# A change to a kernel

A Trainium2 kernel in Tile. Each change is traced through the code before it is run; then its result is given, and at the end why.

## The inputs

The reference program's inputs, by name, type and shape:

~~~text
L0_attn_a_x: float32 [8, 512, 256]
L0_attn_a_Wq: float32 [256, 256]
L0_attn_a_bq: float32 [256]
L0_attn_a_Wk: float32 [256, 256]
L0_attn_a_bk: float32 [256]
L0_attn_a_Wv: float32 [256, 256]
L0_attn_a_bv: float32 [256]
L0_attn_a_Wo: float32 [256, 256]
L0_attn_a_bo: float32 [256]
L0_attn_b_scale1: float32 [256]
L0_attn_b_scale2: float32 [256]
L0_attn_b_wq: float32 [256, 256]
L0_attn_b_wk: float32 [256, 256]
L0_attn_b_wv: float32 [256, 256]
L0_attn_b_wg1: float32 [16, 256]
L0_attn_b_bg1: float32 [16]
L0_attn_b_wg2: float32 [256, 16]
L0_attn_b_bg2: float32 [256]
L0_attn_b_wog: float32 [256, 256]
L0_attn_b_bog: float32 [256]
L0_attn_b_wo: float32 [256, 256]
L0_attn_b_w_gate: float32 [1024, 256]
L0_attn_b_w_up: float32 [1024, 256]
L0_attn_b_w_down: float32 [256, 1024]
L0_ffn_router_w: float32 [16, 256]
L0_ffn_router_b: float32 [16]
L0_ffn_w1: float32 [1024, 256]
L0_ffn_b1: float32 [1024]
L0_ffn_w2: float32 [256, 1024]
L0_ffn_b2: float32 [256]
~~~

## The kernel

This version passes the check below. Parts that the changes do not touch are left out, as marked.

~~~python
import functools
import itertools
from contextlib import ExitStack
import concourse.bass as bass
import concourse.tile as tile
from concourse import mybir
from concourse.masks import make_block_diagonal, make_identity
from concourse._compat import with_exitstack
F32 = mybir.dt.float32
BF16 = mybir.dt.bfloat16
AF = mybir.ActivationFunctionType
ALU = mybir.AluOpType
AX = mybir.AxisListType
PSUM = bass.MemoryType.PSUM
P = 128
NB = 8
L = 512
D = 256
H = 16
DH = 16
NC2 = D // P
NG = 4
U = int(0.6 * L)
DFF = 1024
NF = DFF // P
NBLK = 16
TOPK = NBLK // 4
GATE_TEMP = 16.0
LN_EPS = 1e-5
RMS_EPS = 1e-6
REPL = -(2.0**127)
SENT = -(2.0**126)
MASKED = -1e38
@with_exitstack
def block_kernel(ctx: ExitStack, tc: tile.TileContext, t: dict, out: bass.AP):
    nc = tc.nc
    keep = ctx.enter_context(tc.tile_pool(name="keep", bufs=1))
    xres = keep.tile([P, NB, 4, D], F32, name="xres")
    x_in = t["L0_attn_a_x"].rearrange("b (k p) d -> p b k d", p=P)
    out_v = out.rearrange("b (k p) d -> p b k d", p=P)
    nc.sync.dma_start(out=xres[:, 0], in_=x_in[:, 0])
    ident = keep.tile([P, P], F32, name="ident")
    make_identity(nc, ident)
    eps = keep.tile([P, 1], F32, name="eps")
    nc.gpsimd.memset(eps, LN_EPS)
    def stats(pool, srcs, n, tag):
        st = pool.tile([P, n, 6], F32, tag=tag + "_st", name=tag + "_st")
        mv = pool.tile([P, n, 2], F32, tag=tag + "_mv", name=tag + "_mv")
        rs = pool.tile([P, n], F32, tag=tag + "_rs", name=tag + "_rs")
        for i, src in enumerate(srcs):
            nc.vector.bn_stats(st[:, i, :], src)
            nc.vector.bn_aggr(mv[:, i, :], st[:, i, :])
        nc.scalar.activation(rs, mv[:, :, 1], AF.Sqrt, bias=eps)
        nc.vector.reciprocal(rs, rs)
        return mv, rs
    def normalize(dst, src, mv, rs, i):
        nc.vector.tensor_scalar(
            dst, src, mv[:, i, 0:1], rs[:, i : i + 1], ALU.subtract, ALU.mult
        )
    def load_chunked(pool, name, src, eng):
        n = src.shape[0] // P
        w = pool.tile([P, n, src.shape[1]], F32, tag=name, name=name)
        eng.dma_start(out=w, in_=src.rearrange("(c p) m -> p c m", p=P))
        return w
    def load(pool, name, src, eng):
        w = pool.tile(list(src.shape), F32, tag=name, name=name)
        eng.dma_start(out=w, in_=src)
        return w
    def load_rows(pool, name, src, eng):
        n = src.shape[0]
        w = pool.tile([P, n], F32, tag=name, name=name)
        eng.dma_start(out=w, in_=src.partition_broadcast(P))
        return w
    share = ctx.enter_context(tc.tile_pool(name="share", bufs=1))
    with ExitStack() as outer:
        a_out = outer.enter_context(tc.tile_pool(name="a_out", bufs=1))
        ps_e = outer.enter_context(tc.tile_pool(name="a_e", bufs=3, space=PSUM))
        ps_m = outer.enter_context(tc.tile_pool(name="a_m", bufs=3, space=PSUM))
        ps_f = outer.enter_context(tc.tile_pool(name="a_f", bufs=1, space=PSUM))
        ps_acc = outer.enter_context(tc.tile_pool(name="a_acc", bufs=1, space=PSUM))
        def bank(name):
            return ps_e.tile([P, 512], F32, tag="e", name=name)
        def bank_m(name):
            return ps_m.tile([P, 512], F32, tag="m", name=name)
        def bank_f(name):
            return ps_f.tile([P, 512], F32, tag="f", name=name)
        def acc(name):
            return ps_acc.tile([P, 512], F32, tag="acc", name=name)
        outC = [
            share.tile([P, NC2, L], F32, tag="wide", name=f"outC{b}", bufs=8)
            for b in range(NB)
        ]
        den = a_out.tile([P, L], F32, name="den")
        neg = a_out.tile([P, L], F32, name="neg")
        mx = a_out.tile([P, 4, NB * H], F32, name="mx")
        work = a_out.tile([P, L + 8], F32, name="work")
        m8 = a_out.tile([P, 8], F32, name="m8")
        with ExitStack() as inner:
            a1 = inner.enter_context(tc.tile_pool(name="a1", bufs=1))
            a2 = inner.enter_context(tc.tile_pool(name="a2", bufs=2))
            def load_heads(name, src, eng):
                wp = load_chunked(a1, name + "_pad", src, eng)
                w = a1.tile([P, NC2, D], F32, name=name)
                nc.gpsimd.tensor_copy(
                    w.rearrange("p c (h d) -> p (c h) d", d=DH),
                    wp.rearrange("p c (h q) -> p (c h) q", q=32)[:, :, 0:DH],
                )
                return w
            def load_head_column(name, src, eng):
                w = a1.tile([P, NC2], F32, name=name)
                for h in range(H):
                    r = 16 * (h % 8)
                    eng.dma_start(
                        out=w[r : r + DH, h // 8 : h // 8 + 1],
                        in_=src[32 * (h % 4) : 32 * (h % 4) + DH, h // 4 : h // 4 + 1],
                    )
                return w
            wq = load_heads("wq", t["a_Wq_pad"], nc.scalar)
            wk = load_heads("wk", t["a_Wk_pad"], nc.scalar)
            wv = load_chunked(a1, "wv", t["L0_attn_a_Wv"], nc.scalar)
            bq = load_head_column("bq", t["a_bq_pad"], nc.sync)
            bk = load_head_column("bk", t["a_bk_pad"], nc.sync)
            bv = load_rows(a1, "bv", t["L0_attn_a_bv"], nc.scalar)
            bo = load_rows(a1, "bo", t["L0_attn_a_bo"], nc.scalar)
            for b in range(1, NB):
                nc.sync.dma_start(out=xres[:, b], in_=x_in[:, b])
            head_of = a1.tile([P, 4], F32, name="head_of")
            nc.gpsimd.memset(head_of, 1.0)
            nc.gpsimd.affine_select(
                out=head_of, in_=head_of, compare_op=ALU.is_ge, fill=0.0,
                base=0, pattern=[[-32, 4]], channel_multiplier=1,
            )
            nc.gpsimd.affine_select(
                out=head_of, in_=head_of, compare_op=ALU.is_ge, fill=0.0,
                base=DH - 1, pattern=[[32, 4]], channel_multiplier=-1,
            )
            own = a1.tile([P, 2], F32, name="own")
            one = a1.tile([P, 2], F32, name="one")
            kept = a1.tile([P, 2], F32, name="kept")
            nc.vector.tensor_reduce(own[:, 0:1], head_of, AX.X, ALU.add)
            nc.vector.tensor_scalar(own[:, 1:2], own[:, 0:1], -1.0, 1.0, ALU.mult, ALU.add)
            for e in range(2):
                nc.vector.tensor_reduce(
                    one[:, e : e + 1], ident[:, DH * (1 - e) :: 32], AX.X, ALU.add
                )
            nc.vector.tensor_scalar(kept, one, -1.0, 1.0, ALU.mult, ALU.add)
            vas = []
            for i in range(3):
                va = a1.tile([P, 4 * H // 2, 2, 32], F32, tag=f"va{i}", name=f"va{i}")
                nc.gpsimd.memset(va, 0.0)
                nc.gpsimd.memset(va[:, :, 0, DH : DH + 1], 1.0)
                nc.gpsimd.memset(va[:, :, 1, 0:1], 1.0)
                vas.append(va)
            ln = {}
            for b in range(2):
                mv, rs = stats(a1, [xres[:, b, k, :] for k in range(4)], 4, f"ln{b}")
                for k in range(4):
                    ln[b, k] = (mv[:, k, 0:1], rs[:, k : k + 1])
            def later_stats():
                n = 4 * (NB - 2)
                sm = a1.tile([P, n], F32, name="ln_sm")
                mean = a1.tile([P, n], F32, name="ln_mean")
                rs = a1.tile([P, n], F32, name="ln_rs")
                tiles = [(b, k) for b in range(2, NB) for k in range(4)]
                for i, (b, k) in enumerate(tiles):
                    junk = a2.tile([P, D], F32, tag="junk", name="junk")
                    nc.scalar.activation(
                        junk, xres[:, b, k, :], AF.Identity, accum_out=sm[:, i : i + 1]
                    )
                    if i % 4 == 3:
                        yield
                nc.gpsimd.tensor_scalar(sm, sm, -1.0 / D, None, ALU.mult)
                nc.gpsimd.tensor_scalar(mean, sm, -1.0, None, ALU.mult)
                for i, (b, k) in enumerate(tiles):
                    junk = a2.tile([P, D], F32, tag="junk", name="junk")
                    nc.scalar.activation(
                        junk, xres[:, b, k, :], AF.Square, bias=sm[:, i : i + 1],
                        accum_out=rs[:, i : i + 1],
                    )
                    if i % 4 == 3:
                        yield
                nc.scalar.activation(rs, rs, AF.Sqrt, bias=eps, scale=1.0 / D)
                nc.vector.reciprocal(rs, rs)
                for i, (b, k) in enumerate(tiles):
                    ln[b, k] = (mean[:, i : i + 1], rs[:, i : i + 1])
            fronts = {}
            def front(b, pick):
                xn = a2.tile([P, 4, D], F32, tag="xn", name=f"xn{b}", bufs=1)
                for k in range(4):
                    mean, rs = ln[b, k]
                    nc.vector.tensor_scalar(
                        xn[:, k, :], xres[:, b, k, :], mean, rs, ALU.subtract, ALU.mult
                    )
                nc.gpsimd.tensor_tensor(
                    xres[:, b], xres[:, b],
                    bo.unsqueeze(1).to_broadcast([P, 4, D]), ALU.add,
                )
                xnT = a2.tile([P, NC2, L], F32, tag="xnT", name=f"xnT{b}")
                xsum = a2.tile([P, NC2], F32, tag="xsum", name=f"xsum{b}")
                for c in range(NC2):
                    ps = pick(f"xnT_ps{b}")
                    for k in range(4):
                        nc.tensor.transpose(
                            ps[:, bass.ts(k, P)], xn[:, k, bass.ts(c, P)], ident
                        )
                    nc.scalar.activation(
                        xnT[:, c, :], ps, AF.Identity, accum_out=xsum[:, c : c + 1]
                    )
                    yield
                qs = [
                    a2.tile([P, NC2, L], F32, tag=f"q{e}", name=f"q{e}_{b}", bufs=3)
                    for e in range(2)
                ]
                ks = [
                    a2.tile([P, NC2, L], F32, tag=f"k{e}", name=f"k{e}_{b}", bufs=3)
                    for e in range(2)
                ]
                va = vas[b % 3]
                fronts[b] = (qs, ks, va)
                kb = a2.tile([P, 2, NC2], F32, tag="kb", name=f"kb{b}")
                def project(ps, w, m, c):
                    nc.tensor.matmul(
                        ps, w[:, c, bass.ts(m, P)], xnT[:, c, :],
                        start=(c == 0), stop=(c == NC2 - 1),
                    )
                for m in range(NC2):
                    ps = pick(f"q_ps{b}")
                    for c in range(NC2):
                        project(ps, wq, m, c)
                        if c == 0:
                            yield
                    for e in range(2):
                        nc.vector.tensor_scalar(
                            qs[e][:, m, :], ps, bq[:, m : m + 1], own[:, e : e + 1],
                            ALU.add, ALU.mult,
                        )
                    yield
                    if m == 0:
                        pm = pick(f"km_ps{b}")
                        for mm in range(NC2):
                            for c in range(NC2):
                                nc.tensor.matmul(
                                    pm[:, mm : mm + 1], wk[:, c, bass.ts(mm, P)],
                                    xsum[:, c : c + 1],
                                    start=(c == 0), stop=(c == NC2 - 1),
                                )
                        km = a2.tile([P, NC2], F32, tag="km", name=f"km{b}")
                        nc.vector.scalar_tensor_tensor(
                            km, pm[:, 0:NC2], 1.0 / L, bk, ALU.mult, ALU.add
                        )
                        nc.vector.tensor_tensor(km, bk, km, ALU.subtract)
                        for e in range(2):
                            nc.vector.tensor_scalar(
                                kb[:, e, :], km, kept[:, e : e + 1], one[:, e : e + 1],
                                ALU.mult, ALU.add,
                            )
                        yield
                    ps = pick(f"k_ps{b}")
                    for c in range(NC2):
                        project(ps, wk, m, c)
                        if c == 0:
                            yield
                    for e in range(2):
                        nc.scalar.activation(
                            ks[e][:, m, :], ps, AF.Identity,
                            bias=kb[:, e, m : m + 1], scale=kept[:, e : e + 1],
                        )
                    yield
                for kp in range(2):
                    ps = pick(f"v_ps{b}")
                    for i in range(2):
                        for c in range(NC2):
                            nc.tensor.matmul(
                                ps[:, bass.ts(i, D)],
                                xnT[:, c, bass.ts(2 * kp + i, P)],
                                wv[:, c, :],
                                start=(c == 0), stop=(c == NC2 - 1),
# ... lines 278 to 280 left out
                    for e in range(2):
                        nc.vector.tensor_tensor(
                            va[:, 16 * kp : 16 * kp + 16, e, DH * e : DH * e + DH].rearrange(
                                "p (k x) d -> p k x d", k=2
                            ),
                            ps.rearrange("p (k x e d) -> p k x e d", k=2, e=2, d=DH)[:, :, :, e, :],
                            bv.rearrange("p (x e d) -> p x e d", e=2, d=DH)[:, :, e, :]
                            .unsqueeze(1).to_broadcast([P, 2, H // 2, DH]),
                            ALU.add,
                        )
                    yield
            def place_maxima(b, qs, ks, va):
                pt = bank_f(f"mxT_ps{b}")
                for k in range(4):
                    nc.tensor.transpose(
                        pt[0:H, bass.ts(k, P)], mx[:, k, b * H : (b + 1) * H], ident
                    )
                negT = a2.tile([H, L], F32, tag="negT", name=f"negT{b}")
                nc.scalar.mul(negT, pt[0:H, :], -1.0)
                for e in range(2):
                    for m in range(NC2):
                        nc.sync.dma_start(
                            out=qs[e][DH * (1 - e) :: 32, m, :],
                            in_=negT[8 * e + 4 * m : 8 * e + 4 * m + 4, :],
                        )
                nc.sync.dma_start(out=neg[b * H : (b + 1) * H, :], in_=negT)
            def max_one(b, m, e, k, j, pick):
                qs, ks, _ = fronts[b]
                rows = bass.ts(j, 32)
                r = b * H + 8 * e + 4 * m + j
                s = pick(f"s1_{b}")
                nc.tensor.matmul(
                    s, qs[e][rows, m, bass.ts(k, P)], ks[e][rows, m, :], start=True, stop=True
                )
                nc.vector.tensor_reduce(mx[:, k, r : r + 1], s, AX.X, ALU.max)
            def exp_one(b, m, e, kt, j, pick):
                qs, ks, _ = fronts[b]
                rows = bass.ts(j, 32)
                s = pick(f"s2_{b}")
                nc.tensor.matmul(
                    s, ks[e][rows, m, bass.ts(kt, P)], qs[e][rows, m, :], start=True, stop=True
                )
                ex = a2.tile([P, L], F32, tag="e", name=f"e{b}", bufs=10)
                nc.scalar.activation(ex, s, AF.Exp, scale=1.0 / DH**0.5)
                return ex
            def weigh(av, m, e, kt, es, va):
                for j in range(4):
                    nc.tensor.matmul(
                        av[32 * j : 32 * j + 32, :],
                        va[:, 8 * kt + 4 * m + j, e, :],
                        es[j],
                        start=(kt == 0), stop=(kt == 3),
                    )
            def take(b, m, e, av):
                st = a2.tile([P, L], F32, tag=f"st{e}", name=f"st{e}_{b}")
                nc.scalar.copy(st, av)
                r = b * H + 8 * e + 4 * m
                nc.scalar.dma_start(out=den[r : r + 4, :], in_=st[DH * (1 - e) :: 32, :])
                o = own[:, e : e + 1]
                if e == 0:
                    nc.gpsimd.tensor_scalar(outC[b][:, m, :], st, o, o, ALU.mult, ALU.mult)
                else:
                    nc.gpsimd.tensor_scalar(st, st, o, o, ALU.mult, ALU.mult)
                    nc.gpsimd.tensor_tensor(
                        outC[b][:, m, :], outC[b][:, m, :], st, ALU.add
                    )
            def top_queries():
                nc.vector.memset(work[:, L : L + 8], SENT)
                nc.vector.tensor_copy(work[:, 0:L], neg[:, ::-1])
                left = L - U
                while left > 0:
                    nc.vector.max(out=m8, in_=work[:, 0:L])
                    if left < 8:
                        nc.vector.memset(m8[:, left:8], SENT)
                    nc.vector.match_replace(
                        out=work, in_to_replace=m8, in_values=work, imm_value=REPL
                    )
                    left -= 8
            steps = [
                (b, g // 2, g % 2, k) for b in range(NB) for g in range(4) for k in range(4)
            ]
            LAG = 18
            picks = itertools.cycle((bank, bank_m))
            first = front(0, lambda name: next(picks)(name))
            for _ in range(7):
                next(first)
            pieces = itertools.chain(first, front(1, bank_f))
            others = later_stats()
            av = None
            behind = None
            for n in range(len(steps) + LAG + 1):
                ahead = steps[n] if n < len(steps) else None
                here = steps[n - LAG] if 0 <= n - LAG < len(steps) else None
                if n >= 16 and ahead is not None and ahead[1:] == (0, 0, 0):
                    pieces = front(ahead[0] + 1, bank_f) if ahead[0] + 1 < NB else iter(())
                es = [None] * 4
                for half in range(2):
                    for i in range(4):
                        if here is not None and (i % 2 == half or ahead is None):
                            if ahead is not None or i // 2 == half:
                                pick = bank if ahead is not None or i % 2 == 0 else bank_m
                                es[i] = exp_one(*here, i, pick)
                        if ahead is not None and (i % 2 != half or here is None):
                            if here is not None or i // 2 == half:
                                pick = bank_m if here is not None or i % 2 else bank
                                max_one(*ahead, i, pick)
                    if half == 0 and behind is not None:
                        (b, m, e, kt), done = behind
                        if kt == 0:
                            av = acc(f"av{b}")
                        weigh(av, m, e, kt, done, fronts[b][2])
                        if kt == 3:
                            take(b, m, e, av)
                behind = (here, es) if here is not None else None
                next(pieces, None)
                if n < 16:
                    next(pieces, None)
                    next(others, None)
                if ahead is not None and ahead[1:] == (1, 1, 3):
                    place_maxima(ahead[0], *fronts[ahead[0]])
                    if ahead[0] == NB - 1:
                        top_queries()
        wpool = ctx.enter_context(tc.tile_pool(name="wpool", bufs=1, side="right"))
        wo_a = wpool.tile([P, NC2, D], F32, name="wo_a")
        for h in range(H):
            r = 16 * (h % 8)
            nc.scalar.dma_start(
                out=wo_a[r : r + DH, h // 8, :], in_=t["a_Wo_pad"][32 * h : 32 * h + DH, :]
            )
        rw = wpool.tile([P, NC2, 32], F32, name="rw")
        nc.gpsimd.memset(rw, 0.0)
        nc.sync.dma_start(
            out=rw[:, :, 0:NBLK], in_=t["f_router_wT"].rearrange("(c p) e -> p c e", p=P)
        )
        rb = load_rows(wpool, "rb", t["L0_ffn_router_b"], nc.sync)
        w1 = load_chunked(wpool, "w1", t["f_w1T"], nc.sync)
        b1 = load(wpool, "b1", t["f_b1c"], nc.sync)
        w2 = load_chunked(wpool, "w2", t["f_w2T"], nc.sync)
        b2 = load_rows(wpool, "b2", t["L0_ffn_b2"], nc.sync)
        i32 = wpool.tile([P, 32], F32, name="i32")
        nc.vector.tensor_reduce(
            i32, ident.rearrange("p (i r) -> p r i", r=32), AX.X, ALU.add
        )
        with tc.tile_pool(name="a_tail", bufs=2) as tail:
            spread = tail.tile([P, 2, NC2, P], F32, tag="spread", name="spread", bufs=1)
            for u in range(2):
                for m in range(NC2):
                    for e in range(2):
                        r = 16 * u + 8 * e + 4 * m
                        nc.gpsimd.tensor_copy(
                            spread[:, u, m, :].rearrange("p (j e d) -> p j e d", e=2, d=DH)[
                                :, :, e, :
                            ],
                            i32[:, r : r + 4].unsqueeze(2).to_broadcast([P, 4, DH]),
                        )
            nrm = tail.tile([P, L], F32, tag="nrm", name="nrm", bufs=1)
            rden = tail.tile([P, L], F32, tag="rden", name="rden", bufs=1)
            nc.vector.reciprocal(rden, den)
            nc.vector.scalar_tensor_tensor(
                nrm, work[:, 0:L][:, ::-1], REPL, rden, ALU.not_equal, ALU.mult
            )
            for u in range(2):
                for m in range(NC2):
                    for i in range(4):
                        b = 2 * i + u
                        rows = bass.ts(i, 32)
                        ps = (bank if i % 2 else bank_m)(f"nrm_ps{b}")
                        nc.tensor.matmul(
                            ps, spread[rows, u, m, :], nrm[rows, :], start=True, stop=True
                        )
                        nc.vector.tensor_tensor(
                            outC[b][:, m, :], outC[b][:, m, :], ps, ALU.mult
                        )
    blk_of = wpool.tile([NBLK, DFF], BF16, name="blk_of")
# ... lines 455 to 463 left out
    sel = wpool.tile([P, 2 * NBLK], F32, name="sel")
    nc.gpsimd.memset(sel, 0.0)
    for g in range(2):
        rows = bass.ts(g, 64)
        nc.gpsimd.tensor_copy(sel[rows, bass.ts(g, NBLK)], i32[rows, 0:NBLK])
    ones_h = wpool.tile([P, P], F32, name="ones_h")
    make_block_diagonal(nc, ones_h, DH)
    gather_h = wpool.tile([P, 32], F32, name="gather_h")
    nc.gpsimd.memset(gather_h, 0.0)
    nc.gpsimd.tensor_scalar(gather_h[:, 0 : P // DH], ones_h[:, ::DH], 1.0 / DH, None, ALU.mult)
    spread_h = wpool.tile([P, P], F32, name="spread_h")
    nc.gpsimd.tensor_copy(
        spread_h.rearrange("p (h d) -> p h d", d=DH),
        i32[:, 0 : P // DH].unsqueeze(2).to_broadcast([P, P // DH, DH]),
    )
    q_wk = load_chunked(wpool, "q_wk", t["b_wkT"], nc.sync)
    q_wq = load_chunked(wpool, "q_wq", t["b_wqT"], nc.sync)
    q_wv = load_chunked(wpool, "q_wv", t["b_wvT"], nc.sync)
    q_wog = load_chunked(wpool, "q_wog", t["b_wogT"], nc.sync)
    q_wo = load_chunked(wpool, "q_wo", t["b_woT"], nc.sync)
    q_wg1 = wpool.tile([P, NC2, 32], F32, name="q_wg1")
    q_wg2 = wpool.tile([64, D], F32, name="q_wg2")
    q_bg1 = wpool.tile([64, 1], F32, name="q_bg1")
    for w in (q_wg1, q_wg2, q_bg1):
        nc.gpsimd.memset(w, 0.0)
    nc.sync.dma_start(
        out=q_wg1[:, :, 0:DH], in_=t["b_wg1T"].rearrange("(c p) e -> p c e", p=P)
    )
    for g in range(2):
        nc.sync.dma_start(out=q_wg2[32 * g : 32 * g + DH, :], in_=t["b_wg2T"])
        nc.sync.dma_start(out=q_bg1[32 * g : 32 * g + DH, :], in_=t["b_bg1c"])
    q_bg2 = load(wpool, "q_bg2", t["b_bg2c"], nc.sync)
    q_bog = load(wpool, "q_bog", t["b_bogc"], nc.sync)
    scale1 = load(wpool, "scale1", t["b_scale1c"], nc.sync)
    scale2 = load(wpool, "scale2", t["b_scale2c"], nc.sync)
    w_gate = load_chunked(wpool, "w_gate", t["b_w_gateT"], nc.sync)
    w_up = load_chunked(wpool, "w_up", t["b_w_upT"], nc.sync)
    w_down = load_chunked(wpool, "w_down", t["b_w_downT"], nc.sync)
    nc.gpsimd.tensor_scalar(q_bg2, q_bg2, 1.0 / GATE_TEMP, None, ALU.mult)
    vm = wpool.tile([P, NC2 * H], F32, name="vm")
    wv_heads = q_wv.rearrange("p c (h d) -> p (c h) d", d=DH)
    nc.vector.tensor_reduce(vm, wv_heads, AX.X, ALU.add)
    nc.vector.tensor_scalar(vm, vm, 1.0 / DH, None, ALU.mult)
    nc.vector.tensor_tensor(
        wv_heads, wv_heads, vm.unsqueeze(2).to_broadcast([P, NC2 * H, DH]), ALU.subtract
    )
    ps_h = ctx.enter_context(tc.tile_pool(name="r_h", bufs=3, space=PSUM))
    ps_y = ctx.enter_context(tc.tile_pool(name="r_y", bufs=2, space=PSUM))
    ps_l = ctx.enter_context(tc.tile_pool(name="r_l", bufs=3, space=PSUM))
    post = ctx.enter_context(tc.tile_pool(name="post", bufs=2, reuse_waits="tile"))
    def bank_h(name):
        return ps_h.tile([P, 512], F32, tag="h", name=name)
    def bank_y(name):
        return ps_y.tile([P, 512], F32, tag="y", name=name)
    def bank_l(name):
        return ps_l.tile([P, 512], F32, tag="l", name=name)
    G4 = NB // 2
    def between(units, pieces, n):
        done = 0
        for i, unit in enumerate(units):
            unit()
            while done < n * (i + 1) // len(units):
                next(pieces, None)
                done += 1
        for _ in pieces:
            pass
    def tokens(k, b, n=2):
        return xres[:, b : b + n, k, :]
    def pairs(y):
        return y.rearrange("p (b d) -> p b d", d=D)
    def slice_stats(k):
        return stats(post, [xres[:, b, k, :] for b in range(NB)], NB, "ln")
    def small(tag):
        return post.tile([P, NB], F32, tag=tag, name=tag)
    def shift_of(mean, rs, tag):
        s = small(tag)
        nc.vector.scalar_tensor_tensor(s, mean, -1.0, rs, ALU.mult, ALU.mult)
        return s
    def scaled(src, rs, shift, b):
        dst = post.tile([P, D], F32, tag="row", name="row", bufs=6)
        if shift is None:
            nc.scalar.activation(dst, src, AF.Copy, scale=rs[:, b : b + 1])
        else:
            nc.scalar.activation(
                dst, src, AF.Identity, scale=rs[:, b : b + 1], bias=shift[:, b : b + 1]
            )
        return dst
    def to_channels(rows, dst, scale):
        for c in range(NC2):
            ps = bank_l("chT_ps")
            for i in range(G4):
                nc.tensor.transpose(ps[:, bass.ts(i, P)], rows[i][:, bass.ts(c, P)], ident)
            if scale is not None:
                nc.scalar.activation(dst[:, c, :], ps, AF.Copy, scale=scale[:, c : c + 1])
            elif c == 0:
                nc.vector.tensor_copy(dst[:, c, :], ps)
            else:
                nc.scalar.copy(dst[:, c, :], ps)
            yield
    def channels(name):
        return post.tile([P, NC2, 512], F32, tag="chT", name=name, bufs=7)
    def out_projection(k):
        def unit(b):
            y = bank_y("ao_ps")
            for i in range(2):
                for m in range(NC2):
                    nc.tensor.matmul(
                        y[:, bass.ts(i, D)], outC[b + i][:, m, bass.ts(k, P)], wo_a[:, m, :],
                        start=(m == 0), stop=(m == NC2 - 1),
                    )
            nc.vector.tensor_tensor(tokens(k, b), tokens(k, b), pairs(y), ALU.add)
        return [functools.partial(unit, b) for b in range(0, NB, 2)]
    ready = {}
    ROUTE = 10
    def route(k, key):
        mv, rs = slice_stats(k)
# ... lines 580 to 597 left out
        lgT = post.tile([P, 512], F32, tag="m", name="lgT", bufs=3)
# ... lines 599 to 606 left out
        pr = post.tile(full, F32, tag="pr", name="pr")
# ... lines 608 to 619 left out
        prob = post.tile([P, NB, NBLK + 4], F32, tag="prob", name="prob")
# ... lines 621 to 624 left out
        top = post.tile([P, NB, 8], F32, tag="top", name="top")
# ... lines 626 to 638 left out
        mT = post.tile([NBLK, 2, 512], BF16, tag="mT", name="mT")
# ... lines 640 to 646 left out
    def down(h, w, k, g, u, last):
        b = G4 * g + 2 * u
        y = []
        def unit(i, half):
            if i == 0 and half == 0:
                y.append(bank_y("y_ps"))
            for f in range(NF // 2 * half, NF // 2 * (half + 1)):
                nc.tensor.matmul(
                    y[0][:, bass.ts(i, D)], h[f][:, bass.ts(2 * u + i, P)], w[:, f, :],
                    start=(f == 0), stop=(f == NF - 1),
                )
            if i == 1 and half == 1:
                nc.vector.tensor_tensor(tokens(k, b), tokens(k, b), pairs(y[0]), ALU.add)
                if last:
                    nc.sync.dma_start(out=out_v[:, b : b + 2, k, :], in_=tokens(k, b))
        return [functools.partial(unit, i, half) for i in range(2) for half in range(2)]
    def hidden():
        return post.tile([P, 512], F32, tag="h", name="h", bufs=10)
# ... lines 665 to 711 left out
    def wide(name):
        return share.tile([P, NB, P], F32, tag="wide", name=name, bufs=8)
    def flat(ap):
        return ap.rearrange("p b l -> p (b l)")
    def gla(k):
        mv, rs = slice_stats(k)
# ... lines 718 to 738 left out
        gh = post.tile([64, 512], F32, tag="gh", name="gh", bufs=1)
        nc.scalar.activation(gh, ps[0:64, :], AF.Silu, bias=q_bg1)
        yield
        def project(w, m, g):
            ps = bank_l("proj_ps")
            for c in range(NC2):
                nc.tensor.matmul(
                    ps, w[:, c, bass.ts(m, P)], rT[g][:, c, :],
                    start=(c == 0), stop=(c == NC2 - 1),
                )
            return ps
        def part(x, g):
            return flat(x)[:, bass.ts(g, 512)]
        gates = []
        def gate(m):
            gt = wide("gate")
            gates.append(gt)
            for g in range(2):
                nc.scalar.activation(
                    part(gt, g), project(q_wog, m, g), AF.Silu, bias=q_bog[:, m : m + 1]
                )
                yield
        outs = []
        def heads(m):
# ... lines 763 to 786 left out
            def weights(n):
                d, s, e = chunks[n]
                if d > 0:
                    nc.gpsimd.tensor_tensor(
                        kd[:, s - d : e - d, :], kd[:, s - d : e - d, :], al[:, s:e, :],
                        ALU.mult,
                    )
                mm = post.tile([P, G4, P], F32, tag="m", name="m", bufs=3)
                nc.vector.tensor_tensor(
                    mm[:, 0 : e - s, :], qt[:, s:e, :], kd[:, s - d : e - d, :], ALU.mult
                )
                ms[n] = mm
            weights(0)
            for n, (d, s, e) in enumerate(chunks):
# ... lines 801 to 808 left out
                else:
                    tmp = post.tile([P, G4, P], F32, tag="tmp", name="tmp")
# ... lines 811 to 836 left out
        sd = post.tile([P, 512], F32, tag="sd", name="sd", bufs=1)
        nc.scalar.activation(sd, ps, AF.Sqrt, bias=eps)
# ... lines 839 to 853 left out
        for b in range(0, NB, 2):
# ... lines 855 to 861 left out
            z = post.tile([P, 2, D], F32, tag="z", name="z", bufs=4)
# ... lines 863 to 870 left out
        mv, _ = None, None
        st = post.tile([P, NB, 6], F32, tag="z_st", name="z_st")
        mv = post.tile([P, NB, 2], F32, tag="z_mv", name="z_mv")
# ... lines 874 to 893 left out
    GLA = 76
    def chain(*gens):
        return itertools.chain(*gens)
    def some(gen, n):
        return itertools.islice(gen, n)
# ... lines 899 to 913 left out
def kernel(**inputs):
# ... lines 915 to 917 left out
    def heads_apart(w):
        p = np.zeros((w.shape[0], NG, 4, 32), w.dtype)
        p[..., :DH] = w.reshape(w.shape[0], NG, 4, DH)
        return p.reshape(w.shape[0], NG * P)
    def column(v):
        return v.reshape(-1, P).T
# ... lines 924 to 943 left out
    for name, v in given.items():
        v = np.ascontiguousarray(v)
        arrays[f"in_{name}"] = v
        aps[name] = nc.dram_tensor(
            f"in_{name}", v.shape, mybir.dt.from_np(v.dtype), kind="ExternalInput"
        ).ap()
    out = nc.dram_tensor("out_0", (NB, L, D), F32, kind="ExternalOutput").ap()
# ... lines 951 to 955 left out
~~~

## The check

Each version is built for the chip and then run in the instruction-level simulator with its race detector on. The run must end, and the outputs must be finite and agree with the reference within bounds. A version can fail by a data race, a semaphore race, a deadlock, NaN or inf, wrong values, a read of memory that it has not written, or a refusal by the build. The simulator fills memory that was never written with NaN and refuses most reads of bytes that still belong to an earlier tile. Tile gives a tile its slot at its first write; tiles of one tag take their slots in the order in which the code first writes them, while other ready work may be reordered; a deadlock over slots is found when the kernel is built.

## Change 1, to the kernel above

~~~diff
--- before.py
+++ after.py
@@ -43,6 +43,7 @@
     make_identity(nc, ident)
     eps = keep.tile([P, 1], F32, name="eps")
     nc.gpsimd.memset(eps, LN_EPS)
+    root = keep.tile([P, 1], F32, name="root")
     def stats(pool, srcs, n, tag):
         st = pool.tile([P, n, 6], F32, tag=tag + "_st", name=tag + "_st")
         mv = pool.tile([P, n, 2], F32, tag=tag + "_mv", name=tag + "_mv")
@@ -92,7 +93,7 @@
         ]
         den = a_out.tile([P, L], F32, name="den")
         neg = a_out.tile([P, L], F32, name="neg")
-        mx = a_out.tile([P, 4, NB * H], F32, name="mx")
+        mx = a_out.tile([P, NB, 4, 4 * 4], F32, name="mx")
         work = a_out.tile([P, L + 8], F32, name="work")
         m8 = a_out.tile([P, 8], F32, name="m8")
         with ExitStack() as inner:
@@ -108,21 +109,23 @@
                 return w
             def load_head_column(name, src, eng):
                 w = a1.tile([P, NC2], F32, name=name)
-                for h in range(H):
-                    r = 16 * (h % 8)
+                for g in range(NG):
+                    r = 64 * (g % 2)
                     eng.dma_start(
-                        out=w[r : r + DH, h // 8 : h // 8 + 1],
-                        in_=src[32 * (h % 4) : 32 * (h % 4) + DH, h // 4 : h // 4 + 1],
+                        out=w[r : r + 64, g // 2 : g // 2 + 1],
+                        in_=src.rearrange("(j q) g -> j q g", q=32)[:, 0:DH, g : g + 1],
                     )
                 return w
             wq = load_heads("wq", t["a_Wq_pad"], nc.scalar)
             wk = load_heads("wk", t["a_Wk_pad"], nc.scalar)
             wv = load_chunked(a1, "wv", t["L0_attn_a_Wv"], nc.scalar)
+            nc.scalar.activation(root, eps, AF.Sqrt)
+            nc.sync.dma_start(out=xres[:, 1], in_=x_in[:, 1])
             bq = load_head_column("bq", t["a_bq_pad"], nc.sync)
             bk = load_head_column("bk", t["a_bk_pad"], nc.sync)
-            bv = load_rows(a1, "bv", t["L0_attn_a_bv"], nc.scalar)
-            bo = load_rows(a1, "bo", t["L0_attn_a_bo"], nc.scalar)
-            for b in range(1, NB):
+            bo = load_rows(a1, "bo", t["L0_attn_a_bo"], nc.sync)
+            bv = load_rows(a1, "bv", t["L0_attn_a_bv"], nc.sync)
+            for b in range(2, NB):
                 nc.sync.dma_start(out=xres[:, b], in_=x_in[:, b])
             head_of = a1.tile([P, 4], F32, name="head_of")
             nc.gpsimd.memset(head_of, 1.0)
@@ -152,37 +155,23 @@
                 nc.gpsimd.memset(va[:, :, 1, 0:1], 1.0)
                 vas.append(va)
             ln = {}
-            for b in range(2):
-                mv, rs = stats(a1, [xres[:, b, k, :] for k in range(4)], 4, f"ln{b}")
-                for k in range(4):
-                    ln[b, k] = (mv[:, k, 0:1], rs[:, k : k + 1])
-            def later_stats():
-                n = 4 * (NB - 2)
-                sm = a1.tile([P, n], F32, name="ln_sm")
-                mean = a1.tile([P, n], F32, name="ln_mean")
-                rs = a1.tile([P, n], F32, name="ln_rs")
-                tiles = [(b, k) for b in range(2, NB) for k in range(4)]
-                for i, (b, k) in enumerate(tiles):
-                    junk = a2.tile([P, D], F32, tag="junk", name="junk")
-                    nc.scalar.activation(
-                        junk, xres[:, b, k, :], AF.Identity, accum_out=sm[:, i : i + 1]
-                    )
-                    if i % 4 == 3:
+            def batch_stats(batches):
+                n = 4 * len(batches)
+                st = a2.tile([P, n, 6], F32, tag="ln_st", name="ln_st")
+                mv = a1.tile([P, n, 2], F32, tag=f"ln_mv{n}_{batches[0]}", name="ln_mv")
+                rs = a1.tile([P, n], F32, tag=f"ln_rs{n}_{batches[0]}", name="ln_rs")
+                for i in range(n):
+                    nc.vector.bn_stats(st[:, i, :], xres[:, batches[i // 4], i % 4, :])
+                    nc.vector.bn_aggr(mv[:, i, :], st[:, i, :])
+                    if i < n - 1:
                         yield
-                nc.gpsimd.tensor_scalar(sm, sm, -1.0 / D, None, ALU.mult)
-                nc.gpsimd.tensor_scalar(mean, sm, -1.0, None, ALU.mult)
-                for i, (b, k) in enumerate(tiles):
-                    junk = a2.tile([P, D], F32, tag="junk", name="junk")
-                    nc.scalar.activation(
-                        junk, xres[:, b, k, :], AF.Square, bias=sm[:, i : i + 1],
-                        accum_out=rs[:, i : i + 1],
-                    )
-                    if i % 4 == 3:
-                        yield
-                nc.scalar.activation(rs, rs, AF.Sqrt, bias=eps, scale=1.0 / D)
+                nc.scalar.activation(rs, mv[:, :, 1], AF.Sqrt, bias=eps)
                 nc.vector.reciprocal(rs, rs)
-                for i, (b, k) in enumerate(tiles):
-                    ln[b, k] = (mean[:, i : i + 1], rs[:, i : i + 1])
+                for i in range(n):
+                    ln[batches[i // 4], i % 4] = (mv[:, i, 0:1], rs[:, i : i + 1])
+                yield
+            for _ in batch_stats([0]):
+                pass
             fronts = {}
             def front(b, pick):
                 xn = a2.tile([P, 4, D], F32, tag="xn", name=f"xn{b}", bufs=1)
@@ -289,30 +278,33 @@
                             ALU.add,
                         )
                     yield
-            def place_maxima(b, qs, ks, va):
+            def place_maxima(b, g):
+                e, m = g // 2, g % 2
+                q = fronts[b][0][e]
                 pt = bank_f(f"mxT_ps{b}")
+                nc.tensor.transpose(pt[0:16, 0:P], mx[:, b, g, :], ident)
+                negT = a2.tile([16, P], F32, tag="negT", name=f"negT{b}")
+                nc.scalar.mul(negT, pt[0:16, 0:P], -1.0)
+                r = b * H + 4 * g
                 for k in range(4):
-                    nc.tensor.transpose(
-                        pt[0:H, bass.ts(k, P)], mx[:, k, b * H : (b + 1) * H], ident
-                    )
-                negT = a2.tile([H, L], F32, tag="negT", name=f"negT{b}")
-                nc.scalar.mul(negT, pt[0:H, :], -1.0)
-                for e in range(2):
-                    for m in range(NC2):
-                        nc.sync.dma_start(
-                            out=qs[e][DH * (1 - e) :: 32, m, :],
-                            in_=negT[8 * e + 4 * m : 8 * e + 4 * m + 4, :],
-                        )
-                nc.sync.dma_start(out=neg[b * H : (b + 1) * H, :], in_=negT)
+                    nc.sync.dma_start(
+                        out=q[DH * (1 - e) :: 32, m, bass.ts(k, P)],
+                        in_=negT[4 * k : 4 * k + 4, :],
+                    )
+                    nc.sync.dma_start(
+                        out=neg[r : r + 4, bass.ts(k, P)], in_=negT[4 * k : 4 * k + 4, :]
+                    )
             def max_one(b, m, e, k, j, pick):
                 qs, ks, _ = fronts[b]
                 rows = bass.ts(j, 32)
-                r = b * H + 8 * e + 4 * m + j
                 s = pick(f"s1_{b}")
                 nc.tensor.matmul(
                     s, qs[e][rows, m, bass.ts(k, P)], ks[e][rows, m, :], start=True, stop=True
                 )
-                nc.vector.tensor_reduce(mx[:, k, r : r + 1], s, AX.X, ALU.max)
+                r = 4 * k + j
+                nc.vector.tensor_reduce(
+                    mx[:, b, 2 * e + m, r : r + 1], s, AX.X, ALU.max
+                )
             def exp_one(b, m, e, kt, j, pick):
                 qs, ks, _ = fronts[b]
                 rows = bass.ts(j, 32)
@@ -356,50 +348,87 @@
                         out=work, in_to_replace=m8, in_values=work, imm_value=REPL
                     )
                     left -= 8
+            FIRST, LAST = 6, 14
             steps = [
                 (b, g // 2, g % 2, k) for b in range(NB) for g in range(4) for k in range(4)
             ]
-            LAG = 18
-            picks = itertools.cycle((bank, bank_m))
-            first = front(0, lambda name: next(picks)(name))
-            for _ in range(7):
+            maxima = [(s, j) for s in steps for j in (1, 3, 0, 2)]
+            issued = 0
+            queue = []
+            def some_maxima(n, pick):
+                nonlocal issued
+                for s, j in maxima[issued : issued + n]:
+                    max_one(*s, j, pick(j))
+                    issued += 1
+                    if s[3] == 3 and j == 2:
+                        b, g = s[0], 2 * s[2] + s[1]
+                        place_maxima(b, g)
+                        if (b, g) == (NB - 1, 3):
+                            top_queries()
+            both = itertools.cycle((bank, bank_m))
+            first = front(0, lambda name: next(both)(name))
+            next(first)
+            for _ in batch_stats([1]):
+                pass
+            for _ in range(6):
                 next(first)
             pieces = itertools.chain(first, front(1, bank_f))
-            others = later_stats()
+            of_batch = 0
+            done = 0
+            roots = itertools.chain(batch_stats([2, 3]), batch_stats([4, 5, 6, 7]))
+            behind = None
+            def finish(item):
+                nonlocal av
+                (b, m, e, kt), done = item
+                if kt == 0:
+                    av = acc(f"av{b}")
+                weigh(av, m, e, kt, done, fronts[b][2])
+                if kt == 3:
+                    take(b, m, e, av)
             av = None
-            behind = None
-            for n in range(len(steps) + LAG + 1):
-                ahead = steps[n] if n < len(steps) else None
-                here = steps[n - LAG] if 0 <= n - LAG < len(steps) else None
-                if n >= 16 and ahead is not None and ahead[1:] == (0, 0, 0):
-                    pieces = front(ahead[0] + 1, bank_f) if ahead[0] + 1 < NB else iter(())
+            for n in range(len(steps) + FIRST + 1):
+                here = steps[n - FIRST] if 0 <= n - FIRST < len(steps) else None
                 es = [None] * 4
-                for half in range(2):
-                    for i in range(4):
-                        if here is not None and (i % 2 == half or ahead is None):
-                            if ahead is not None or i // 2 == half:
-                                pick = bank if ahead is not None or i % 2 == 0 else bank_m
-                                es[i] = exp_one(*here, i, pick)
-                        if ahead is not None and (i % 2 != half or here is None):
-                            if here is not None or i // 2 == half:
-                                pick = bank_m if here is not None or i % 2 else bank
-                                max_one(*ahead, i, pick)
-                    if half == 0 and behind is not None:
-                        (b, m, e, kt), done = behind
-                        if kt == 0:
-                            av = acc(f"av{b}")
-                        weigh(av, m, e, kt, done, fronts[b][2])
-                        if kt == 3:
-                            take(b, m, e, av)
+                if here is None and issued < len(maxima):
+                    some_maxima(4, lambda j: bank if j % 2 else bank_m)
+                elif issued == len(maxima):
+                    if here is not None:
+                        for i in range(4):
+                            es[i] = exp_one(*here, i, bank if i % 2 else bank_m)
+                    if behind is not None:
+                        finish(behind)
+                else:
+                    lead = issued // 4 - (n - FIRST)
+                    for half in range(2):
+                        odd = maxima[issued][1] % 2 if issued < len(maxima) else half
+                        for i in range(2):
+                            j = 2 * i + (1 - odd if half == 0 else first_odd)
+                            if half == 0:
+                                first_odd = odd
+                            es[j] = exp_one(*here, j, bank)
+                            some_maxima(1, lambda j: bank_m)
+                        if half == 0:
+                            if n % 4 == 0 and lead < LAST:
+                                some_maxima(2, lambda j: bank_m)
+                            if behind is not None:
+                                finish(behind)
                 behind = (here, es) if here is not None else None
-                next(pieces, None)
-                if n < 16:
+                if n % 2 == 0 or n >= 14:
+                    next(roots, None)
+                at = min(issued, len(maxima) - 1)
+                b = maxima[at][0][0]
+                if b != of_batch:
+                    for _ in pieces:
+                        pass
+                    of_batch, done = b, 0
+                    pieces = front(b + 1, bank_f) if b + 1 < NB else iter(())
+                if b == 0:
                     next(pieces, None)
-                    next(others, None)
-                if ahead is not None and ahead[1:] == (1, 1, 3):
-                    place_maxima(ahead[0], *fronts[ahead[0]])
-                    if ahead[0] == NB - 1:
-                        top_queries()
+                    next(pieces, None)
+                    continue
+                while done < 16 * (issued - 64 * b) / 60:
+                    next(pieces, None)
+                    done += 1
         wpool = ctx.enter_context(tc.tile_pool(name="wpool", bufs=1, side="right"))
         wo_a = wpool.tile([P, NC2, D], F32, name="wo_a")
         for h in range(H):
~~~

### Trace

1. The diff, hunk by hunk.
 - `root`: a new [P,1] tile in `keep`.
 - `mx`: reshaped from [P,4,128] to [P,8,4,16].
 - `load_head_column`: four DMAs of 64 partitions replace sixteen of 16.
 - Loads: a Sqrt into `root`; `xres[:, 1]` is loaded earlier; `bo` and `bv` move to `nc.sync`; the remaining load loop starts at 2.
 - Statistics: `batch_stats` replaces `stats` for batches 0 and 1 and `later_stats` for the rest. Its tags are `ln_st` (a2, 2 slots), `ln_mv…` and `ln_rs…`.
 - `place_maxima`: runs per group instead of per batch; it touches the single `f` bank, `negT`, `q` and `neg`.
 - `max_one`: new index into `mx`.
 - Main loop: `FIRST`, `LAST`, `some_maxima`, `finish`, and new pacing of `pieces` and `roots`.

2. `root`. `nc.scalar.activation(root, eps, AF.Sqrt)` reads `eps`, which `nc.gpsimd.memset(eps, LN_EPS)` writes earlier. Nothing reads `root`. The result is finite and both operands are SBUF, legal for ScalarE.

3. `load_head_column`. For group g the destination rows are 64*(g%2) to +64, in column g//2. Source element (j, d) is row 32j+d of column g, and it lands at 64*(g%2)+16j+d. The old code, with h=4g+j, wrote r=16*(h%8)=64*(g%2)+16j in column h//8=g//2. The values agree. g=0 and 1 fill column 0, and g=2 and 3 fill column 1, so all 128×2 elements are written.
 Do the shapes fit? The output is [64,1] and the input view is [4,16,1]: 64 elements each, in the same order, but a different number of dims. The partition side steps only in dim 0, which is the form the Trainium skill requires on an SBUF DMA operand. The extra dim is on the DRAM side. No printed line shows whether the builder compares shapes literally, so a residual risk of a build refusal stays.

4. Loads. `xres[:, 0]` is loaded at the top, 1 next, and 2 to 7 in the loop: every batch once. `bo` and `bv` keep their names and sources. Both are traced before their readers in `front`, so Tile orders them.

5. `batch_stats`. For [0], n=4: three yields, then the Sqrt, the `ln` entries, and a last yield, all drained by `for _ in batch_stats([0])`. For [1] it drains after `next(first)`, before `front(1)` exists. `roots` gives [2,3] with n=8: yields after i=0..6, then `ln` is set before the 8th yield. Calls fall at n=0,2,4,6,8,10,12 (seven) and n=14 (the eighth), so `ln[2,*]` and `ln[3,*]` exist after the `next(roots, None)` of n=14.
 Does `front(2)` run before that? That needs the maxima count, taken next.

6. Maxima counts. For n=0..5, four each: 24 at the start of n=6. At n=6 and 7: 28, 32. At n=8, `lead`=8-2=6<14, so six: 38. Then 42, 46, 50; at n=12 six: 56; then 60; at n=14: 64. `b` becomes 1 at n=14, after the `next(roots…)` line. `front(2)` is created there, and `done < 16 * 0 / 60` is false, so its body starts at n=15. `ln[2,*]` exists by then. The 16 calls for [4,5,6,7] end at n=30, while `front(4)` needs 192 maxima. This closes with the `n >= 14` clause.

7. Front of batch 0. The first m=0 maximum needs xnT twice, q twice, km and k twice: seven yields. `next(first)` plus six gives seven. Maxima with m=1 start at number 32, in n=8; by then sixteen more pieces have run, against four needed. The first `weigh` is at n=7, after fourteen more pieces: 21 in all. The tail of `front` is partly left out, but the passing loop gave each front from batch 2 on exactly 16 calls before its maxima began, so 16 suffice. `front(1)` must be complete by maximum 64: n=0..13 give 28 calls, and the `b != of_batch` branch drains any rest.

8. A middle batch boundary. Do maxima of batch b+1 get traced before `front(b+1)` ends? Let r=issued-64b. An iteration issues 4 or 6, and counts stay even. From r=58 the largest result is 64, no crossing, and the drain follows. Crossing needs r≥60 at the start, where the earlier iteration's `done < 16 * r / 60` has forced at least 16 calls. All pieces of the next front are then traced, so `fronts[b+1]` is complete.

9. `place_maxima` indices. A step is (b, m, e, k), with m=g//2 and e=g%2. `max_one` writes `mx[:, b, 2 * e + m, 4 * k + j]`. The caller passes g = 2*s[2]+s[1] = 2e+m, and `place_maxima` decodes e=g//2, m=g%2. The order (1,3,0,2) ends with j==2, so at k=3 all sixteen columns are written. The transpose gives [16,128] with row 4k+j; `negT[4 * k : 4 * k + 4, :]` is the four heads for query slice k. It goes to four partitions of `q` at stride 32 and to `neg` rows 16b+4g, equal to the old 16b+8e+4m and to the `den` rows. The last group in order is m=1, e=1, g=3, so `top_queries` follows the last `neg` write.

10. Does an exp get traced before its row is placed? Exp step i=n-6 belongs to group i//4, which needs 16*(i//4+1) maxima, at most 4i+16. At the start of n there are at least 24+4i. At i=0: 24 against 16. At i=4: 42 against 32. At the end all 512 are issued. The placement always precedes the exp in the code, and Tile orders the DMA writes of `q` before the matmul reads. Maxima of the same group precede the placement, so their reads see the zero row.

11. The single `f` slot. Placement can now fall between a front's c=0 and c=1 matmul, while `q_ps` holds the slot. Can that lock? The c=1 matmul is later in the code than `pt`'s transpose, but it depends only on weights and `xnT`, not on `pt`. Tile may run it while `pt` waits, since it is not a first write of the tag and other ready work may be reordered. The evacuation goes into `qs`, whose old slot belongs to b-3, with every reader already traced. The wait has no return edge. `negT` has two slots, each released by eight DMAs that need nothing later.

12. Reuse over three slots. Extra maxima stop at `lead < LAST`, so the lead stays near 14 steps, under a batch. When `front(b+2)` starts, exps are in batch b, so q, k and `vas` of b-1 have no later reader. Exp tiles: at most about eight live against `bufs=10`. The `acc` bank is taken at kt=0 and copied at kt=3 in the same order as before.

13. The pair order in `half`. With odd=1, half 0 takes j=0,2 and half 1 takes j=1,3; with odd=0 the reverse. All four `es` are filled before the next `finish`. If `issued` reached 512 mid-iteration, `some_maxima` would issue nothing and the exps would still run. The last n=134 has `here` None and finishes the last step.

14. PSUM pools are unchanged at 3+3+1+1 banks. SBUF shrinks: `junk` and the larger `negT` go, and 768 bytes of `ln_st` come in.

15. Weighing. No fault was established. The sharpest new access is the early placement into `q`, closed by 24+4i≥4i+16; the slot question is closed by the independence of the c=1 matmul. What remains is the [64,1] against [4,16,1] DMA and the builder's slot handling. The forecast is a pass.

Verdict before the run: it passes the check (chance of passing: 77 in 100).

### Result

The version passed the check.

## Why change 1 passed

A near version produced NaN or inf:

~~~text
NonfiniteError: mxT_ps0_454 has 2048 nan elements, 100%
~~~

From that version to this one:

~~~diff
--- before.py
+++ after.py
@@ -362,5 +362,5 @@
                     issued += 1
                     if s[3] == 3 and j == 2:
-                        b, g = s[0], 2 * s[1] + s[2]
+                        b, g = s[0], 2 * s[2] + s[1]
                         place_maxima(b, g)
                         if (b, g) == (NB - 1, 3):
~~~

The easiest place to break is the group number handed to `place_maxima`. The step tuple is `(b, g // 2, g % 2, k)`, unpacked by `max_one` as b, m, e, k, and its maxima go to `mx[:, b, 2 * e + m, r : r + 1]`. Since s[1] is m and s[2] is e, the caller's `2 * s[2] + s[1]` names the same plane, and `e, m = g // 2, g % 2` recovers the pair for `q` and `neg`.

The near version computes `2 * s[1] + s[2]`, which is 2m+e. Group (m, e) = (0, 0) still gives 0. The second group, (0, 1), fills plane 2, but the caller asks for plane 1, whose maxima belong to (1, 0) and have not been issued. The transpose of `mx[:, b, g, :]` therefore reads memory that was never written and puts it in `pt[0:16, 0:P]`: 16 × 128 = 2048 elements. The message, `mxT_ps0_454 has 2048 nan elements, 100%`, gives that count and batch 0; that it is this second placement is likely from the order, as the message does not give g.

The rule comes from the code, since both sides must number groups alike, and from the check, which fills unwritten memory with NaN.

On a chip. No chip run of this version is shown, and a pass in the simulator leaves that open.

The trace in hindsight. The forecast was right. Step 9 decided it: it matched `max_one`'s plane with the caller's g and the decoding, and showed all sixteen columns written before the transpose. One statement is off: step 12 says that the lead stays near 14 steps, but it is 6 at n=8, grows by half a step every four iterations and reaches 14 only at n=69; it stays under a batch, so that step's conclusion holds. The counts of steps 6, 8 and 10 hold on recount, 24, 38, 56 and 64 among them. Step 15 names placement timing as the sharpest access; the near version shows that the plane number mattered as much. Step 7's piece count rests partly on the left-out end of `front`. The pass settles, for the build, step 3's doubt over the [64,1] against [4,16,1] DMA and step 11's doubt over the single `f` slot.

To carry over. When a buffer is re-indexed by group and its consumer starts to run per group, check that writer, caller and decoder combine the tuple's fields in the same order, using a group whose two fields differ.
